# A change to a kernel

A Trainium2 kernel in Tile for eight cores. Each change is traced through the code before it is run; then its result is given, and at the end why.

## The inputs

From the reference program:

~~~python
kernel_name = 'mk_seq_postln_d1_jaxref_r8_63c4c4'
~~~

The reference program's inputs, by name, type and shape, before any split over the cores:

~~~text
L0_attn_x: bfloat16 [32, 256, 128]
L0_attn_W_kv: bfloat16 [128, 32]
L0_attn_g_kv: bfloat16 [32]
L0_attn_W_kdec: bfloat16 [32, 128]
L0_attn_W_vdec: bfloat16 [32, 128]
L0_attn_W_q: bfloat16 [128, 64]
L0_attn_W_qdec: bfloat16 [64, 128]
L0_attn_W_krope: bfloat16 [128, 512]
L0_attn_W_qrope: bfloat16 [64, 512]
L0_attn_W_o: bfloat16 [128, 128]
L0_ffn_gate_w: bfloat16 [8, 128]
L0_ffn_w1: bfloat16 [8, 128, 512]
L0_ffn_b1: bfloat16 [8, 512]
L0_ffn_w2: bfloat16 [8, 512, 128]
L0_ffn_b2: bfloat16 [8, 128]
~~~

## The kernel

This version passes the check below.

~~~python
import contextlib
import numpy as np
import concourse.bass as bass
import concourse.tile as tile
from concourse import mybir
AF = mybir.ActivationFunctionType
ALU = mybir.AluOpType
AX = mybir.AxisListType
F32 = mybir.dt.float32
BF = mybir.dt.bfloat16
H16 = mybir.dt.float16
I32 = mybir.dt.int32
ET = mybir.EngineType
NB = 4
T = 256
D = 128
NH = 16
E = 8
HID = 512
NT = 8
SCALE = 1.0 / np.sqrt(np.float32(40.0))
Z_LO = 2.0 ** -80
Z_HI = 2.0 ** 80
F16_LIM = 4.0e9
def input_shard_spec():
    return {"L0_attn_x": (("core_a", "core_b", "hbm"), None, None)}
FILL = 6
def run(gen):
    for _ in gen:
        pass
def _tables():
    inv = 1.0 / 10000.0 ** (np.arange(0, 32, 2, dtype=np.float32) / 32)
    fr = np.outer(np.arange(T, dtype=np.float32), inv).astype(np.float32)
    c, s = np.cos(fr).T, np.sin(fr).T
    cos = np.tile(np.concatenate([c, c], 0), (4, 1))
    sin = np.tile(np.concatenate([-s, s], 0), (4, 1))
    rows = np.arange(128)
    jm = np.stack([((rows % 32) // 8 == j) for j in range(4)], 1).astype(np.float32)
    tri = np.where(np.arange(256)[None, :] <= rows[:, None], 0.0, -1.0e30)
    tri2 = np.where(np.arange(256)[None, :] <= rows[:, None] + 128, 0.0, -1.0e30)
    tab = np.concatenate([cos, sin], 1).astype(np.float16)
    return tab, jm, np.concatenate([tri, tri2], 1).astype(np.float32)
def kernel(tc, ins, outs):
    nc = tc.nc
    V, A, G, P, S = nc.vector, nc.scalar, nc.gpsimd, nc.tensor, nc.sync
    out = outs[0]
    i_ = {k.replace("L0_attn_", "").replace("L0_ffn_", ""): v for k, v in ins.items()}
    tab_np, jm_np, tri_np = _tables()
    tab_d = nc.inline_tensor(tab_np, name="rope_tab")
    jm_d = nc.inline_tensor(jm_np, name="jm_tab")
    tri_d = nc.inline_tensor(tri_np, name="tri_tab")
    with (
        tc.tile_pool(name="const", bufs=1) as cp,
        tc.tile_pool(name="work", bufs=3) as wp,
        tc.tile_pool(name="pt", bufs=6) as ptp,
        tc.tile_pool(name="psS", bufs=2, space=bass.MemoryType.PSUM) as psS,
        tc.tile_pool(name="psM", bufs=3, space=bass.MemoryType.PSUM) as psM,
        tc.tile_pool(name="psV", bufs=1, space=bass.MemoryType.PSUM) as psV,
        contextlib.ExitStack() as order,
    ):
        order.enter_context(tc.manual_schedule(engines={ET.PE, ET.Activation, ET.DVE}))
        pool_order = contextlib.ExitStack()
        pool_order.enter_context(tc.manual_schedule(engines={ET.Pool}))
        def const(shape, dt, name):
            return cp.tile(shape, dt, name=name)
        one1 = const([128, 1], F32, "one1")
        V.memset(one1[:], 1.0)
        dmy = const([128, 1], F32, "dmy")
        eyb = const([128, 128], BF, "eyb")
        V.memset(eyb[:], 1.0)
        G.affine_select(out=eyb[:], in_=eyb[:], pattern=[[1, 128]], compare_op=ALU.is_equal, fill=0.0, base=0, channel_multiplier=-1)
        eyh = const([128, 128], H16, "eyh")
        V.tensor_copy(out=eyh[:], in_=eyb[:])
        mhalf = const([128, 2], F32, "mhalf")
        V.memset(mhalf[:], -0.5)
        wz = const([128, 512], BF, "wz")
        V.memset(wz[:], 0.0)
        wt = psV.tile([128, 512], F32, name="pv")
        def warm(n):
            for _ in range(n):
                P.matmul(wt[:], lhsT=wz[:, 0:128], rhs=wz[:], start=True, stop=True)
        warm(5)
        xs = [const([128, 2, D], BF, f"xs{b}") for b in range(NB)]
        xv = i_["x"].rearrange("b (h p) d -> b p h d", p=128)
        tab = const([128, 512], H16, "tab")
        jm = const([128, 4], F32, "jm")
        wq = const([128, 128], BF, "wq")
        wkv = const([128, 32], BF, "wkv")
        wkr = const([128, 512], BF, "wkr")
        wqr = const([128, 512], BF, "wqr")
        wqd = const([128, 128], BF, "wqd")
        wkd = const([32, 256], BF, "wkd")
        gkv = const([32, 1], BF, "gkv")
        wo = const([128, 128], BF, "wo")
        gw = const([8, 128], BF, "gw")
        b2 = const([8, 128], BF, "b2")
        w1 = const([128, E, HID], BF, "w1")
        w1b = const([128, E, HID], BF, "w1b")
        w2 = const([128, E, 4, D], BF, "w2")
        V.memset(wq[:, 64:128], 0.0)
        V.memset(wqr[64:128, :], 0.0)
        G.memset(wqd[64:128, :], 0.0)
        S.dma_start(out=xs[0][:], in_=xv[0])
        A.dma_start(out=wq[:, 0:64], in_=i_["W_q"][:, :])
        A.dma_start(out=wkr[:], in_=i_["W_krope"][:, :])
        S.dma_start(out=tab[:], in_=tab_d[:, :])
        A.dma_start(out=wqr[0:64, :], in_=i_["W_qrope"][:, :])
        S.dma_start(out=wkv[:], in_=i_["W_kv"][:, :])
        S.dma_start(out=gkv[:], in_=i_["g_kv"].rearrange("(c o) -> c o", o=1))
        S.dma_start(out=wkd[:, 0:128], in_=i_["W_kdec"][:, :])
        S.dma_start(out=wkd[:, 128:256], in_=i_["W_vdec"][:, :])
        S.dma_start(out=wqd[0:64, :], in_=i_["W_qdec"][:, :])
        S.dma_start(out=jm[:], in_=jm_d[:, :])
        A.activation(out=dmy[:], in_=one1[:], func=AF.Exp)
        for b in range(1, NB):
            S.dma_start(out=xs[b][:], in_=xv[b])
        S.dma_start(out=wo[:], in_=i_["W_o"][:, :])
        S.dma_start(out=gw[:], in_=i_["gate_w"][:, :])
        S.dma_start(out=b2[:], in_=i_["b2"][:, :])
        zro_d = nc.inline_tensor(np.zeros((1, E * HID // 2), np.float32), name="zero_row")
        S.dma_start(out=w1b[0:1, :, :].bitcast(F32), in_=zro_d.rearrange("o (e h) -> o e h", e=E))
        w1row = i_["w1"][:, 0:1, :].rearrange("e o h -> o e h")
        for g in range(2):
            es = slice(4 * g, 4 * g + 4)
            S.dma_start(out=w1[1:128, es, :], in_=i_["w1"][es, 1:128, :].rearrange("e d h -> d e h"))
            S.dma_start(out=w1[0:1, es, :], in_=i_["b1"][es].rearrange("(o e) h -> o e h", o=1))
            S.dma_start(out=w1b[1:128, es, :], in_=w1row[:, es, :].broadcast_to([127, 4, HID]))
            S.dma_start(out=w2[:, es, :, :], in_=i_["w2"][es].rearrange("e (c p) d -> p e c d", p=128))
        wkrot = const([128, 16, 2, 16], BF, "wkrot")
        wqrot = const([128, 16, 2, 16], BF, "wqrot")
        for src, rot, eng in ((wkr, wkrot, A), (wqr, wqrot, G)):
            sr = src.rearrange("p (n h d) -> p n h d", n=16, h=2)
            for h in range(2):
                if eng is A:
                    A.copy(out=rot[:, :, h, :], in_=sr[:, :, 1 - h, :])
                else:
                    G.tensor_copy(out=rot[:, :, h, :], in_=sr[:, :, 1 - h, :])
        wk_p = wkr.rearrange("p (j c) -> p j c", j=4)
        wq_p = wqr.rearrange("p (j c) -> p j c", j=4)
        wk_r = wkrot[:].rearrange("p (j i) h d -> p j (i h d)", j=4)
        wq_r = wqrot[:].rearrange("p (j i) h d -> p j (i h d)", j=4)
        gkf = const([32, 1], F32, "gkf")
        G.tensor_scalar(out=gkf[:], in0=gkv[:], scalar1=float(np.sqrt(32.0)), scalar2=None, op0=ALU.mult)
        wkd2 = const([32, 256], BF, "wkd2")
        G.tensor_scalar(out=wkd2[:, 0:128].rearrange("p (i j d) -> p i j d", i=4, j=4), in0=wkd[:, 0:128].rearrange("p (j i d) -> p i j d", i=4, j=4), scalar1=gkf[:, 0:1], scalar2=None, op0=ALU.mult)
        G.tensor_scalar(out=wkd2[:, 128:256], in0=wkd[:, 128:256], scalar1=gkf[:, 0:1], scalar2=None, op0=ALU.mult)
        wqd2 = const([128, 128], BF, "wqd2")
        G.tensor_copy(out=wqd2[:].rearrange("p (i j d) -> p i j d", i=4, j=4), in_=wqd.rearrange("p (j i d) -> p i j d", i=4, j=4))
        xT = [const([128, T], BF, f"xT{b}") for b in range(NB)]
        Va = [const([128, 2, NH, 9], BF, f"Va{b}") for b in range(NB)]
        kvnT = [const([32, T], H16, f"kvnT{b}") for b in range(NB)]
        on = [const([128, 2, NH, 8], BF, f"on{b}") for b in range(NB)]
        zall = const([128, NB, 2, NH], F32, "zall")
        x1 = [const([128, 2, D], H16, f"x1{b}") for b in range(NB)]
        x1T = [const([128, T], H16, f"x1T{b}") for b in range(NB)]
        GRP = ((0,), (1,), (2,), (3,))
        where = {b: (c, 2 * i) for c, bs in enumerate(GRP) for i, b in enumerate(bs)}
        Gt = [const([128, 2 * len(bs), E], F32, f"Gt{c}") for c, bs in enumerate(GRP)]
        GT = [const([8, 256 * len(bs)], BF, f"GT{c}") for c, bs in enumerate(GRP)]
        lg = [const([128, 2 * len(bs), E], F32, f"lg{c}") for c, bs in enumerate(GRP)]
        acc = [const([128, 2, D], F32, f"acc{b}") for b in range(NB)]
        for b in range(NB):
            G.memset(Va[b][:, :, :, 8:9], 1.0)
        def prep(b):
            st = state[b] = {}
            pt = psM.tile([128, 512], BF, name="m")
            for t in range(2):
                P.transpose(pt[:, 128 * t:128 * t + 128], xs[b][:, t, :], eyb[:])
            A.copy(out=xT[b][:], in_=pt[:, 0:256])
            yield
            st["qcT"] = q_prep(b, H16, wp)
            pk = psM.tile([128, 512], F32, name="m")
            for t in range(2):
                P.matmul(pk[:, 32 * t:32 * t + 32], lhsT=xT[b][:, 128 * t:128 * t + 128], rhs=wkv[:], start=True, stop=True)
            ms = wp.tile([128, 2], F32, name="ms")
            kv = wp.tile([128, 2, 32], F32, name="kv")
            sqj = wp.tile([128, 2, 32], F32, name="sqj")
            for t in range(2):
                A.activation(out=sqj[:, t, :], in_=pk[:, 32 * t:32 * t + 32], func=AF.Square, accum_out=ms[:, t:t + 1])
            A.copy(out=kv[:].rearrange("p t c -> p (t c)"), in_=pk[:, 0:64])
            yield
            rs = wp.tile([128, 2], F32, name="rs")
            G.tensor_scalar(out=ms[:], in0=ms[:], scalar1=32e-6, scalar2=None, op0=ALU.add)
            G.tensor_tensor(out=rs[:], in0=ms[:], in1=mhalf[:], op=ALU.pow)
            kvn = wp.tile([128, 2, 32], H16, name="kvn")
            G.tensor_tensor(out=kvn[:], in0=kv[:], in1=rs[:].unsqueeze(2).broadcast_to([128, 2, 32]), op=ALU.mult)
            yield
            yield
            pt = psM.tile([128, 512], H16, name="m")
            for t in range(2):
                P.transpose(pt[0:32, 128 * t:128 * t + 128], kvn[:, t, :], eyh[:])
            A.copy(out=kvnT[b][:], in_=pt[0:32, 0:256])
            yield
            st["QKc"], st["KcM"] = content(b, H16, wp, st["qcT"])
            yield
            pv = psM.tile([128, 512], F32, name="m")
            for t in range(2):
                P.matmul(pv[:, 128 * t:128 * t + 128], lhsT=kvnT[b][:, 128 * t:128 * t + 128], rhs=wkd2[:, 128:256], start=True, stop=True)
            A.copy(out=Va[b][:, :, :, 0:8], in_=pv[:, 0:256].rearrange("p (t h d) -> p t h d", t=2, h=NH))
        def q_prep(b, dt, pool):
            pq = psM.tile([128, 512], F32, name="m")
            P.matmul(pq[:, 0:256], lhsT=wq[:], rhs=xT[b][:], start=True, stop=True)
            qcT = pool.tile([128, T], dt, name="qcT")
            A.copy(out=qcT[:], in_=pq[:, 0:256])
            return qcT
        def content(b, dt, pool, qcT):
            pc = psM.tile([128, 512], F32, name="m")
            P.matmul(pc[:, 0:256], lhsT=wqd2[:], rhs=qcT[:], start=True, stop=True)
            P.matmul(pc[:, 256:512], lhsT=wkd2[:, 0:128], rhs=kvnT[b][:], start=True, stop=True)
            QKc = pool.tile([128, 512], dt, name="QKc")
            A.copy(out=QKc[:], in_=pc[:])
            KcM = pool.tile([128, 4, T], dt, name="KcM")
            for j in range(4):
                V.tensor_scalar(out=KcM[:, j, :], in0=QKc[:, 256:512], scalar1=jm[:, j:j + 1], scalar2=None, op0=ALU.mult)
            return QKc, KcM
        def rope_part(b, j, n, ra, qcT):
            wp_, wr_, rhs = ((wk_p, wk_r, xT[b]), (wq_p, wq_r, qcT))[n]
            p = psM.tile([128, 512], F32, name="m")
            P.matmul(p[:, 0:256], lhsT=wp_[:, j], rhs=rhs[:], start=True, stop=True)
            P.matmul(p[:, 256:512], lhsT=wr_[:, j], rhs=rhs[:], start=True, stop=True)
            V.tensor_tensor(out=ra[:, n, :, :].rearrange("p a t -> p (a t)"), in0=p[:], in1=tab[:], op=ALU.mult)
        def rope_add(kq, ra):
            V.tensor_tensor(out=kq[:], in0=ra[:, :, 0, :], in1=ra[:, :, 1, :], op=ALU.add)
        def rope(b, j, dt, pool, qcT):
            ra = pool.tile([128, 2, 2, T], dt, name="ra")
            for n in range(2):
                rope_part(b, j, n, ra, qcT)
            kq = pool.tile([128, 2, T], dt, name="kq")
            rope_add(kq, ra)
            return kq
        def finish_batch(b, po):
            rz = wp.tile([128, 2, NH], F32, name="rz")
            V.tensor_copy(out=zall[:, b, :, :], in_=po[:, :, :, 8])
            V.reciprocal(out=rz[:], in_=zall[:, b, :, :])
            V.tensor_tensor(out=on[b][:], in0=po[:, :, :, 0:8], in1=rz[:].unsqueeze(3).broadcast_to([128, 2, NH, 8]), op=ALU.mult)
            yield
            yield
        def new_po():
            pvt = psV.tile([128, 512], F32, name="pv")
            return pvt[:, 0:288].rearrange("p (q h d) -> p q h d", q=2, h=NH)
        state = {}
        steps = [(b, j) for b in range(NB) for j in range(4)]
        kqs, sts, pts, pos_ = {}, {}, {}, {}
        def scores(g):
            b, j, ip = g // 8, (g // 2) % 4, g % 2
            kq, QKc, KcM = kqs[g // 2], state[b]["QKc"], state[b]["KcM"]
            st = psS.tile([128, 2, 512], F32, name="S")
            for (k0, q0, n, c0) in ((0, 0, 256, 0), (128, 128, 128, 256)):
                for kk, qq, first in ((kq[:, 0, :], kq[:, 1, :], True), (KcM[:, j, :], QKc[:, 0:256], False)):
                    for u in range(2):
                        r = slice(32 * (2 * ip + u), 32 * (2 * ip + u) + 32)
                        P.matmul(st[:, u, c0:c0 + n], lhsT=kk[r, k0:k0 + 128], rhs=qq[r, q0:q0 + n], start=first, stop=not first)
            for _ in range(FILL):
                P.matmul(st[:, 0, 384:512], lhsT=eyb[:], rhs=eyb[:], start=True, stop=True)
            sts[g] = st
        def softmax_exp(g):
            st = sts.pop(g)
            pt = ptp.tile([128, 2, 3, 128], BF, name="PT")
            A.activation(out=pt[:].rearrange("p u a q -> p u (a q)"), in_=st[:, :, 0:384], func=AF.Exp, scale=float(SCALE))
            dg = pt[:, :, 0:3:2, :]
            G.affine_select(out=dg, in_=dg, pattern=[[0, 2], [0, 2], [1, 128]], compare_op=ALU.is_ge, fill=0.0, base=0, channel_multiplier=-1)
            pts[g] = pt
        def values(g):
            b, j, ip = g // 8, (g // 2) % 4, g % 2
            if g % 8 == 0:
                pos_[b] = new_po()
            pt, po = pts.pop(g), pos_[b]
            for u in range(2):
                h = 4 * j + 2 * ip + u
                P.matmul(po[:, 0, h, :], lhsT=pt[:, u, 0, :], rhs=Va[b][:, 0, h, :], start=True, stop=True)
                P.matmul(po[:, 1, h, :], lhsT=pt[:, u, 1, :], rhs=Va[b][:, 0, h, :], start=True, stop=False)
                P.matmul(po[:, 1, h, :], lhsT=pt[:, u, 2, :], rhs=Va[b][:, 1, h, :], start=False, stop=True)
        def attn_slow(b, sp, tri):
            qcT = q_prep(b, BF, sp)
            QKc, KcM = content(b, BF, sp, qcT)
            po = new_po()
            for j in range(4):
                kq = rope(b, j, BF, sp, qcT)
                for i in range(4):
                    h = 4 * j + i
                    r = slice(32 * i, 32 * i + 32)
                    for q in range(2):
                        n = 128 * (q + 1)
                        sps = psM.tile([128, 512], F32, name="m")
                        qs = slice(128 * q, 128 * q + 128)
                        P.matmul(sps[:, 0:n], lhsT=kq[r, 1, qs], rhs=kq[r, 0, 0:n], start=True, stop=False)
                        P.matmul(sps[:, 0:n], lhsT=QKc[r, qs], rhs=KcM[r, j, 0:n], start=False, stop=True)
                        sm = sp.tile([128, 256], F32, name="sm")
                        V.tensor_tensor(out=sm[:, 0:n], in0=sps[:, 0:n], in1=tri[:, 256 * q:256 * q + n], op=ALU.add)
                        mx = sp.tile([128, 1], F32, name="mx")
                        V.tensor_reduce(out=mx[:], in_=sm[:, 0:n], op=ALU.max, axis=AX.X)
                        V.tensor_scalar(out=sm[:, 0:n], in0=sm[:, 0:n], scalar1=mx[:, 0:1], scalar2=None, op0=ALU.subtract)
                        pe = sp.tile([128, 256], BF, name="pe")
                        A.activation(out=pe[:, 0:n], in_=sm[:, 0:n], func=AF.Exp, scale=float(SCALE))
                        ptt = psM.tile([128, 512], BF, name="m")
                        for c in range(q + 1):
                            P.transpose(ptt[:, 128 * c:128 * c + 128], pe[:, 128 * c:128 * c + 128], eyb[:])
                        pts = sp.tile([128, 256], BF, name="pts")
                        V.tensor_copy(out=pts[:, 0:n], in_=ptt[:, 0:n])
                        for c in range(q + 1):
                            P.matmul(po[:, q, h, :], lhsT=pts[:, 128 * c:128 * c + 128], rhs=Va[b][:, c, h, :], start=(c == 0), stop=(c == q))
            run(finish_batch(b, po))
        def layernorm(src, dst):
            st = wp.tile([128, 2, 6], F32, name="bst")
            mv = wp.tile([128, 2, 2], F32, name="bmv")
            for t in range(2):
                V.bn_stats(out=st[:, t, :], in_=src[:, t, :])
            for t in range(2):
                V.bn_aggr(out=mv[:, t, :], in_=st[:, t, :])
            yield
            rs = wp.tile([128, 2], F32, name="brs")
            ve = wp.tile([128, 2], F32, name="bve")
            G.tensor_scalar(out=ve[:], in0=mv[:, :, 1], scalar1=1e-5, scalar2=None, op0=ALU.add)
            G.tensor_tensor(out=rs[:], in0=ve[:], in1=mhalf[:], op=ALU.pow)
            yield
            yield
            for t in range(2):
                V.tensor_scalar(out=dst[:, t, :], in0=src[:, t, :], scalar1=mv[:, t, 0:1], scalar2=rs[:, t:t + 1], op0=ALU.subtract, op1=ALU.mult)
        def post(b):
            c, o = where[b]
            pt = psM.tile([128, 512], BF, name="m")
            for t in range(2):
                P.transpose(pt[:, 128 * t:128 * t + 128], on[b][:, t, :, :].rearrange("p h d -> p (h d)"), eyb[:])
            oT = wp.tile([128, 256], BF, name="oT")
            A.copy(out=oT[:], in_=pt[:, 0:256])
            yield
            pa = psM.tile([128, 512], F32, name="m")
            for t in range(2):
                P.matmul(pa[:, 128 * t:128 * t + 128], lhsT=xT[b][:, 128 * t:128 * t + 128], rhs=eyb[:], start=True, stop=False)
                P.matmul(pa[:, 128 * t:128 * t + 128], lhsT=oT[:, 128 * t:128 * t + 128], rhs=wo[:], start=False, stop=True)
            r = wp.tile([128, 2, D], F32, name="r")
            A.copy(out=r[:].rearrange("p t d -> p (t d)"), in_=pa[:, 0:256])
            yield
            yield from layernorm(r[:], x1[b][:])
            yield
            px = psM.tile([128, 512], H16, name="m")
            for t in range(2):
                P.transpose(px[:, 128 * t:128 * t + 128], x1[b][:, t, :], eyh[:])
            A.copy(out=x1T[b][:], in_=px[:, 0:256])
            G.memset(x1T[b][0:1, :], 1.0)
            yield
            pg = psM.tile([128, 512], F32, name="m")
            for t in range(2):
                P.matmul(pg[:, 8 * t:8 * t + 8], lhsT=x1T[b][:, 128 * t:128 * t + 128], rhs=gwT[:], start=True, stop=True)
            V.tensor_copy(out=lg[c][:, o:o + 2, :].rearrange("p t e -> p (t e)"), in_=pg[:, 0:16])
            yield
        def gates(c):
            nt = 2 * len(GRP[c])
            top = wp.tile([128, nt, 8], F32, name="top")
            for t in range(nt):
                V.max(out=top[:, t, :], in_=lg[c][:, t, :])
            ls = wp.tile([128, nt, E], F32, name="ls")
            V.tensor_tensor(out=ls[:], in0=lg[c][:], in1=top[:, :, 0:1].broadcast_to([128, nt, E]), op=ALU.subtract)
            mk = wp.tile([128, nt, E], F32, name="mk")
            V.tensor_tensor(out=mk[:], in0=lg[c][:], in1=top[:, :, 1:2].broadcast_to([128, nt, E]), op=ALU.is_ge)
            yield
            th = wp.tile([128, nt, E], F32, name="th")
            A.activation(out=th[:], in_=ls[:], func=AF.Tanh, scale=0.5)
            yield
            yield
            num = wp.tile([128, nt, E], F32, name="num")
            V.tensor_scalar(out=num[:], in0=th[:], scalar1=1.0, scalar2=None, op0=ALU.add)
            den = wp.tile([128, nt, E], F32, name="den")
            V.tensor_scalar(out=den[:], in0=th[:], scalar1=-1.0, scalar2=1.0, op0=ALU.mult, op1=ALU.add)
            V.reciprocal(out=den[:], in_=den[:])
            ex = wp.tile([128, nt, E], F32, name="ex")
            V.tensor_tensor(out=ex[:], in0=num[:], in1=den[:], op=ALU.mult)
            me = wp.tile([128, nt, E], F32, name="me")
            V.tensor_tensor(out=me[:], in0=mk[:], in1=ex[:], op=ALU.mult)
            s8 = wp.tile([128, nt], F32, name="s8")
            V.tensor_reduce(out=s8[:], in_=ex[:], op=ALU.add, axis=AX.X)
            s2 = wp.tile([128, nt], F32, name="s2")
            V.tensor_reduce(out=s2[:], in_=me[:], op=ALU.add, axis=AX.X)
            dn = wp.tile([128, nt], F32, name="dn")
            V.scalar_tensor_tensor(out=dn[:], in0=s8[:], scalar=1e-9, in1=s2[:], op0=ALU.mult, op1=ALU.add)
            rc = wp.tile([128, nt], F32, name="rc")
            V.reciprocal(out=rc[:], in_=dn[:])
            V.tensor_tensor(out=Gt[c][:], in0=me[:], in1=rc[:].unsqueeze(2).broadcast_to([128, nt, E]), op=ALU.mult)
            gb = wp.tile([128, nt, E], BF, name="gb")
            G.tensor_copy(out=gb[:], in_=Gt[c][:])
            yield
            yield
            pgt = psM.tile([128, 512], BF, name="m")
            for t in range(nt):
                P.transpose(pgt[0:8, 128 * t:128 * t + 128], gb[:, t, :], eyb[:])
            A.copy(out=GT[c][:], in_=pgt[0:8, 0:128 * nt])
            yield
            for b in GRP[c]:
                o = 128 * where[b][1]
                pb = psM.tile([128, 512], F32, name="m")
                for t in range(2):
                    P.matmul(pb[:, 128 * t:128 * t + 128], lhsT=GT[c][:, o + 128 * t:o + 128 * t + 128], rhs=b2[:], start=True, stop=True)
                V.tensor_tensor(out=acc[b][:], in0=pb[:, 0:256].rearrange("p (t d) -> p t d", t=2), in1=x1[b][:], op=ALU.add)
            yield
        phs, hTs = {}, {}
        def ffn_up(n):
            b, e = n // 8, n % 8
            ph = psS.tile([128, 2, 512], F32, name="S")
            for k in range(4):
                P.matmul(ph[:, k // 2, 256 * (k % 2):256 * (k % 2) + 256], lhsT=w1p[e][:, 128 * k:128 * k + 128], rhs=x1T[b][:], start=True, stop=True)
            phs[n] = ph
        def ffn_gelu(n, pool):
            ph = phs.pop(n)
            hT = pool.tile([128, 4, 256], BF, name="hT")
            A.activation(out=hT[:].rearrange("p k t -> p (k t)"), in_=ph[:].rearrange("p k t -> p (k t)"), func=AF.Gelu)
            hTs[n] = hT
        def ffn_down(n):
            b, e = n // 8, n % 8
            c, o = where[b]
            hT = hTs.pop(n)
            py = psM.tile([128, 512], F32, name="m")
            for t in range(2):
                for k in range(4):
                    P.matmul(py[:, 128 * t:128 * t + 128], lhsT=hT[:, k, 128 * t:128 * t + 128], rhs=w2[:, e, k, :], start=(k == 0), stop=(k == 3))
            for t in range(2):
                V.scalar_tensor_tensor(out=acc[b][:, t, :], in0=py[:, 128 * t:128 * t + 128], scalar=Gt[c][:, o + t, e:e + 1], in1=acc[b][:, t, :], op0=ALU.mult, op1=ALU.add)
        ov = out.rearrange("(r c) (h p) d -> c h p r d", r=8, p=128)
        nsend = [0]
        def send(b, carry=None):
            w = 256 if carry is None else 258
            nsend[0] += 1
            fin = const([128, w], BF, f"fin{nsend[0]}")
            yield from layernorm(acc[b][:], fin[:, 0:256].rearrange("p (t d) -> p t d", t=2))
            if carry is not None:
                V.tensor_copy(out=fin[:, 256:258], in_=carry[:].broadcast_to([128, 2]))
            every = const([128, 8, w], BF, f"every{nsend[0]}")
            with tc.collective(replica_groups=[list(range(8))], shared_outs=[every[:]], sems=1) as cc:
                (recv,) = cc.sems
                inc = cc.remote_dma_broadcast_einops(every[:], fin[:], remote_sem=recv, repeat="R p f -> S p R f")
                cc.wait_inc(recv, inc, acquire=[every[:]])
            for h in range(2):
                S.dma_start(out=ov[b, h], in_=every[:, :, 128 * h:128 * h + 128])
            if carry is not None:
                for _ in range(5):
                    yield
                yield from chip_flag(every)
        gwT = const([128, 8], H16, "gwT")
        w1p = [const([128, HID], BF, f"w1p{e}") for e in range(E)]
        def late_consts():
            gw2 = const([8, 128], F32, "gw2")
            G.tensor_copy(out=gw2[:], in_=gw[:])
            gw3 = const([8, 128], H16, "gw3")
            G.tensor_scalar(out=gw3[:], in0=gw2[:], scalar1=gw2[:, 0:1], scalar2=None, op0=ALU.subtract)
            yield
            pgw = psM.tile([128, 512], H16, name="m")
            P.transpose(pgw[:, 0:8], gw3[:], eyh[0:8, 0:8])
            A.copy(out=gwT[:], in_=pgw[:, 0:8])
            yield
        def make_w1p(e):
            V.tensor_tensor(out=w1p[e][:], in0=w1[:, e, :], in1=w1b[:, e, :], op=ALU.subtract)
        ss = const([128, 8], F32, "ss")
        okt = const([128, 130], F32, "okt")
        def guard():
            sq = const([128, 512], F32, "sq")
            onesf = const([128, 128], F32, "onesf")
            V.memset(onesf[:], 1.0)
            V.memset(ss[:], 0.0)
            for b in range(NB):
                A.activation(out=sq[:, 0:256], in_=xs[b][:].rearrange("p a b -> p (a b)"), func=AF.Square, accum_out=ss[:, b:b + 1])
                yield
            A.activation(out=sq[:], in_=wkr[:], func=AF.Square, accum_out=ss[:, 4:5])
            yield
            A.activation(out=sq[:, 0:64], in_=wq[:, 0:64], func=AF.Square, accum_out=ss[:, 5:6])
            A.activation(out=sq[0:64, :], in_=wqr[0:64, :], func=AF.Square, accum_out=ss[0:64, 6:7])
            yield
            A.activation(out=sq[0:64, 0:128], in_=wqd[0:64, :], func=AF.Square, accum_out=ss[0:64, 7:8])
            yield
            psg = psM.tile([128, 512], F32, name="m")
            P.matmul(psg[:, 0:8], lhsT=onesf[:], rhs=ss[:], start=True, stop=True)
            fr = const([128, 8], F32, "fr")
            V.tensor_copy(out=fr[:], in_=psg[:, 0:8])
            xx = const([128, 2], F32, "xx")
            V.tensor_reduce(out=xx[:, 0:1], in_=ss[:, 0:4], op=ALU.add, axis=AX.X)
            V.tensor_tensor(out=xx[:, 1:2], in0=fr[:, 6:7], in1=fr[:, 7:8], op=ALU.add)
            V.tensor_scalar(out=fr[:, 4:6], in0=fr[:, 4:6], scalar1=xx[:, 0:1], scalar2=2.0, op0=ALU.mult, op1=ALU.mult)
            V.tensor_tensor(out=fr[:, 5:6], in0=fr[:, 5:6], in1=xx[:, 1:2], op=ALU.mult)
            V.tensor_scalar(out=okt[:, 128:130], in0=fr[:, 4:6], scalar1=F16_LIM, scalar2=None, op0=ALU.is_le)
        okb = const([128, 1], BF, "okb")
        def flags():
            t1 = wp.tile([128, 128], F32, name="t1")
            zf = zall[:].rearrange("p b a h -> p (b a h)")
            V.tensor_scalar(out=t1[:], in0=zf, scalar1=Z_LO, scalar2=None, op0=ALU.is_ge)
            V.scalar_tensor_tensor(out=okt[:, 0:128], in0=zf, scalar=Z_HI, in1=t1[:], op0=ALU.is_le, op1=ALU.mult)
            okr = wp.tile([128, 1], F32, name="okr")
            V.tensor_reduce(out=okr[:], in_=okt[:], op=ALU.add, axis=AX.X)
            V.tensor_scalar(out=okb[:], in0=okr[:], scalar1=130.0, scalar2=None, op0=ALU.is_equal)
        def chip_flag(every):
            cnt = wp.tile([128, 1], F32, name="cnt")
            V.tensor_reduce(out=cnt[:], in_=every[:, :, 256], op=ALU.add, axis=AX.X)
            yield
            pf = psM.tile([128, 512], F32, name="m")
            P.matmul(pf[0:1, 0:1], lhsT=cnt[:], rhs=one1[:], start=True, stop=True)
            V.tensor_scalar(out=flag[:], in0=pf[0:1, 0:1], scalar1=1024.0, scalar2=None, op0=ALU.not_equal)
        def after_attention(b):
            yield from finish_batch(b, pos_[b])
            yield from post(b)
            if b == GRP[where[b][0]][-1]:
                yield from gates(where[b][0])
        flag = const([1, 1], I32, "flag")
        live = []
        def advance():
            for g in list(live):
                if next(g, True):
                    live.remove(g)
        ras = {}
        def rope_slot(s_, n):
            if s_ >= len(steps):
                return
            b, j = steps[s_]
            if n == 0:
                ras[s_] = wp.tile([128, 2, 2, T], H16, name="ra")
            rope_part(b, j, n, ras[s_], state[b]["qcT"])
            if n == 1:
                kqs[s_] = wp.tile([128, 2, T], H16, name="kq")
                rope_add(kqs[s_], ras[s_])
        g0 = prep(0)
        next(g0)
        warm(1)
        next(g0)
        warm(1)
        rope_slot(0, 0)
        warm(1)
        rope_slot(0, 1)
        warm(2)
        next(g0)
        next(g0)
        next(g0)
        warm(2)
        rope_slot(1, 0)
        next(g0)
        warm(3)
        rope_slot(1, 1)
        for _ in g0:
            pass
        warm(3)
        scores(0)
        NG = 8 * NB
        LAG = 2
        for g in range(NG):
            b = g // 8
            if g % 8 == 0 and b + 1 < NB:
                live.append(prep(b + 1))
            if g == 9:
                live.append(late_consts())
            if g == 12:
                live.append(guard())
            softmax_exp(g)
            advance()
            if g + 1 < NG:
                scores(g + 1)
            rope_slot(g // 2 + 2, g % 2)
            if g >= LAG:
                values(g - LAG)
                if (g - LAG) % 8 == 7:
                    live.append(after_attention((g - LAG) // 8))
            if g in (20, 24, 28):
                make_w1p((g - 20) // 4)
        pool_order.close()
        def expert_slots(n0, n1, pool, extra):
            ffn_up(n0)
            for n in range(n0, n1):
                ffn_gelu(n, pool)
                extra(n)
                if n + 1 < n1:
                    ffn_up(n + 1)
                if n > n0:
                    ffn_down(n - 1)
            ffn_down(n1 - 1)
        def extra_slot(n):
            if n + 3 < E:
                make_w1p(n + 3)
            if n < LAG:
                values(NG - LAG + n)
                if n == LAG - 1:
                    live.append(after_attention(NB - 1))
            if n == LAG + 3:
                flags()
            if n in (9, 18, 25):
                b = {9: 0, 18: 1, 25: 2}[n]
                live.append(send(b, okb if b == 1 else None))
            advance()
        expert_slots(0, 32, wp, extra_slot)
        live.append(send(3))
        while live:
            advance()
        bad = nc.values_load(flag[0:1, 0:1], min_val=0, max_val=1)
        with tc.If(bad != 0):
            with tc.tile_pool(name="slow", bufs=1) as sp:
                tri = sp.tile([128, 512], F32, name="tri")
                S.dma_start(out=tri[:], in_=tri_d[:, :])
                for b in range(NB):
                    attn_slow(b, sp, tri)
                    run(post(b))
                for c in range(len(GRP)):
                    run(gates(c))
                expert_slots(0, 32, sp, lambda n: None)
                for b in range(NB):
                    run(send(b))
~~~

## The check

Each version is built for the chip and then run in the instruction-level simulator with its race detector on. The run must end, and the outputs must be finite and agree with the reference within bounds. A version can fail by a data race, a semaphore race, a deadlock, NaN or inf, wrong values, a read of memory that it has not written, or a refusal by the build. The simulator fills memory that was never written with NaN and refuses most reads of bytes that still belong to an earlier tile. Tile gives a tile its slot at its first write; tiles of one tag take their slots in the order in which the code first writes them, while other ready work may be reordered; a deadlock over slots is found when the kernel is built. The race detector takes semaphore waits and drains, with what follows from them, as order. Queue order serves between TensorE's matmuls and transposes, except in the row-tile case below; on another engine it does not order a compute instruction's write after an earlier compute instruction's read, whatever the distance. It also counts as data races, when nothing orders them, two engines on one PSUM bank and 32-partition quadrant, reads included; two matmuls from different row tiles of one tiling mode into one bank and quadrant; and two Pool instructions in which different Q7 cores both read or both write the same 16 partitions, the cores being counted from each operand's start partition. A wait on an engine's compute instruction covers its earlier compute instructions. Most reads of SBUF or PSUM bytes last written under another tensor's name are refused, padding included.

## Change 1, to the kernel above

~~~diff
--- before.py
+++ after.py
@@ -24,7 +24,7 @@
 F16_LIM = 4.0e9
 def input_shard_spec():
     return {"L0_attn_x": (("core_a", "core_b", "hbm"), None, None)}
-FILL = 6
+FILL = 2
 def run(gen):
     for _ in gen:
         pass
@@ -241,22 +241,22 @@
         state = {}
         steps = [(b, j) for b in range(NB) for j in range(4)]
         kqs, sts, pts, pos_ = {}, {}, {}, {}
-        def scores(g):
-            b, j, ip = g // 8, (g // 2) % 4, g % 2
-            kq, QKc, KcM = kqs[g // 2], state[b]["QKc"], state[b]["KcM"]
-            st = psS.tile([128, 2, 512], F32, name="S")
+        def scores(st):
+            b, j = steps[st]
+            kq, QKc, KcM = kqs[st], state[b]["QKc"], state[b]["KcM"]
+            S2 = [psS.tile([128, 2, 512], F32, name="S") for _ in range(2)]
+            sts[2 * st], sts[2 * st + 1] = S2
             for (k0, q0, n, c0) in ((0, 0, 256, 0), (128, 128, 128, 256)):
                 for kk, qq, first in ((kq[:, 0, :], kq[:, 1, :], True), (KcM[:, j, :], QKc[:, 0:256], False)):
-                    for u in range(2):
-                        r = slice(32 * (2 * ip + u), 32 * (2 * ip + u) + 32)
-                        P.matmul(st[:, u, c0:c0 + n], lhsT=kk[r, k0:k0 + 128], rhs=qq[r, q0:q0 + n], start=first, stop=not first)
+                    for i in range(4):
+                        r = slice(32 * i, 32 * i + 32)
+                        P.matmul(S2[i // 2][:, i % 2, c0:c0 + n], lhsT=kk[r, k0:k0 + 128], rhs=qq[r, q0:q0 + n], start=first, stop=not first)
             for _ in range(FILL):
-                P.matmul(st[:, 0, 384:512], lhsT=eyb[:], rhs=eyb[:], start=True, stop=True)
-            sts[g] = st
+                P.matmul(S2[0][:, 0, 384:512], lhsT=eyb[:], rhs=eyb[:], start=True, stop=True)
         def softmax_exp(g):
-            st = sts.pop(g)
+            sc = sts.pop(g)
             pt = ptp.tile([128, 2, 3, 128], BF, name="PT")
-            A.activation(out=pt[:].rearrange("p u a q -> p u (a q)"), in_=st[:, :, 0:384], func=AF.Exp, scale=float(SCALE))
+            A.activation(out=pt[:].rearrange("p u a q -> p u (a q)"), in_=sc[:, :, 0:384], func=AF.Exp, scale=float(SCALE))
             dg = pt[:, :, 0:3:2, :]
             G.affine_select(out=dg, in_=dg, pattern=[[0, 2], [0, 2], [1, 128]], compare_op=ALU.is_ge, fill=0.0, base=0, channel_multiplier=-1)
             pts[g] = pt
@@ -534,27 +534,30 @@
             pass
         warm(3)
         scores(0)
-        NG = 8 * NB
-        LAG = 2
-        for g in range(NG):
-            b = g // 8
-            if g % 8 == 0 and b + 1 < NB:
-                live.append(prep(b + 1))
-            if g == 9:
+        NS = len(steps)
+        for st in range(NS):
+            b, j = steps[st]
+            if st == 0 or (j == 3 and b + 2 < NB):
+                live.append(prep(b + 1 if st == 0 else b + 2))
+            if st == 4:
                 live.append(late_consts())
-            if g == 12:
+            if st == 6:
                 live.append(guard())
-            softmax_exp(g)
+            softmax_exp(2 * st)
             advance()
-            if g + 1 < NG:
-                scores(g + 1)
-            rope_slot(g // 2 + 2, g % 2)
-            if g >= LAG:
-                values(g - LAG)
-                if (g - LAG) % 8 == 7:
-                    live.append(after_attention((g - LAG) // 8))
-            if g in (20, 24, 28):
-                make_w1p((g - 20) // 4)
+            rope_slot(st + 2, 0)
+            if st:
+                values(2 * st - 2)
+                values(2 * st - 1)
+                if j == 0:
+                    live.append(after_attention(b - 1))
+            softmax_exp(2 * st + 1)
+            advance()
+            rope_slot(st + 2, 1)
+            if st + 1 < NS:
+                scores(st + 1)
+            if st in (9, 11, 13):
+                make_w1p((st - 9) // 2)
         pool_order.close()
         def expert_slots(n0, n1, pool, extra):
             ffn_up(n0)
@@ -569,11 +572,11 @@
         def extra_slot(n):
             if n + 3 < E:
                 make_w1p(n + 3)
-            if n < LAG:
-                values(NG - LAG + n)
-                if n == LAG - 1:
-                    live.append(after_attention(NB - 1))
-            if n == LAG + 3:
+            if n == 0:
+                values(2 * NS - 2)
+                values(2 * NS - 1)
+                live.append(after_attention(NB - 1))
+            if n == 4:
                 flags()
             if n in (9, 18, 25):
                 b = {9: 0, 18: 1, 25: 2}[n]
@@ -593,6 +596,6 @@
                     run(post(b))
                 for c in range(len(GRP)):
                     run(gates(c))
-                expert_slots(0, 32, sp, lambda n: None)
+                expert_slots(0, 32, wp, lambda n: None)
                 for b in range(NB):
                     run(send(b))
~~~

### Trace

1. The hunks in order.
 - `FILL = 6` becomes 2: fewer filler matmuls into the psS bank.
 - `scores` takes a step index, allocates two `S` tiles (psS, bufs 2, two banks each), interleaves four row tiles and places the filler in `S2[0]`. `softmax_exp` renames a local.
 - The main loop runs over 16 steps, with two exps and two advances each. It moves `prep`, `values`, `after_attention`, `rope_slot`, `late_consts`, `guard` and `make_w1p`.
 - `extra_slot` does both trailing `values` at n=0 and `flags()` at n=4.
 - The slow path's `hT` comes from `wp` instead of `sp`.

2. FILL. The filler writes `S2[0][:, 0, 384:512]`. The exp reads `sc[:, :, 0:384]`, so nothing reads those columns. `start=True` clears the bits of the whole bank, but both groups of that bank have ended by then. Fewer fillers change time only. In `S2[1]`, columns 384:512 are not written by this step and are not read either. Closed.

3. Banks in `scores`. Is a bank written by two row tiles of one mode? Row tile i writes `S2[i // 2][:, i % 2, ...]`. Each u spans 512 fp32, which is 2 KiB, one bank.
 - i=0 and i=1 take the two banks of `S2[0]`; i=2 and i=3 take the two of `S2[1]`. The four row tiles have four separate banks.
 - On the next step two tiles are again taken from two slots. Whichever slot each receives, the old contents must first be released by an exp on ScalarE that waited for the older matmuls, so a new row tile cannot overlap an old one there.
 - The filler is a 128-row matmul, so it is another tiling mode than the 32-row ones. The race rule names row tiles of one mode. It stands three matmuls after the last write of its bank (i=0), further away than the single one before.

4. Accumulation bits. Per bank the order is: first into 0:256, second added into 0:256, first into 256:384 with `start=True`, second added there. By the Trainium skill's PSUM page the third clears the bits of the whole bank but not the data. The 0:256 group is already complete, since the c0 loop is outermost. No group loses a partial sum. Columns 0:384 are all written before the exp. Closed.

5. psS slots. `scores(st + 1)` needs both slots. Is a reader of either slot issued later than that? In trip st the text order is `softmax_exp(2 * st)`, then `softmax_exp(2 * st + 1)`, then `scores(st + 1)`. Both reads precede it. On st=0, `scores(0)` fills both slots, exps 0 and 1 read them, and `scores(1)` follows. On st=15 no scores are issued, and `ffn_up(0)` takes a slot released by exp 30. The PE queue therefore waits on ScalarE work that precedes it in the program. ScalarE work between the exps (`A.copy` in `prep`) waits on PE matmuls also written earlier. There is no cycle. The cost is less overlap.

6. Names. `sts[2 * st], sts[2 * st + 1] = S2` matches the pops by g. The loop variable `st` is at kernel scope; `scores`, `prep` and `layernorm` keep their own locals, and `chip_flag` and `ffn_up` do not use it. `NG` and `LAG` are gone; their printed uses in `extra_slot` are replaced. `values` still takes g. Both tiles carry `name="S"`, as `ph` does, so they share the tag.

7. `prep` timing. A `prep` takes seven `next` calls: `qcT` is set in the 2nd, `QKc` and `KcM` in the 6th, `Va` in the 7th.
 - prep(1) is appended at st=0: calls 1,2 in st 0, 3,4 in st 1, 5,6 in st 2, 7 in st 3. `rope_slot(4, 0)` runs in st 2 after call 5, so `qcT` exists. `scores(4)` is at the end of st 3, after call 6. `values(8)` is in st 5, after call 7.
 - prep(2) is appended at st=3 (`j == 3 and b + 2 < NB`): call 5 precedes `rope_slot(8, 0)` in st 6, call 6 is in st 5, and `scores(8)` is in st 7.
 - prep(3) is appended at st=7: `rope_slot(12, 0)` is in st 10, `scores(12)` in st 11. At st=11, b+2=4 adds nothing. All four batches are prepared once.

8. Buffers in `wp` (bufs 3). Does a fourth `qcT`, `QKc` or `KcM` wait on a reader written later? QKc of batch 3 is written in st 9; QKc of batch 0 was last read by `scores(3)` in st 2. `kq[st+2]` is written in trip st while `kq[st+1]` awaits its scores; `kq[st-1]`, whose slot is reused, was read two trips ago. `ra` is consumed within its trip. Closed.

9. PT tiles (bufs 6). At exp 2st the live ones are 2st-2, 2st-1 and 2st. Both old ones are consumed before exp 2st+1. At most three are live.

10. The single `pv` slot. Can `new_po` for batch b precede the reads of batch b-1? At st=4, `values(6)` and `values(7)` run, then `after_attention(0)` is appended. The second `advance()` of st 4 executes `finish_batch`'s three VectorE ops. `values(8)`, which opens a new po, comes in st 5. The same holds at st 8 and 12. Batch 3: `values(30)`, `values(31)` and the append are at n=0, and the `advance()` at the end of `extra_slot` reads po. `wt`'s last warm precedes `scores(0)`, before po of batch 0 in st 1. Closed.

11. Late consumers. `after_attention` takes 18 calls (2 + 8 + 7 yields, then the end).
 - Batch 0 gets 23 by the end of st 15, before `ffn_up(0)`.
 - Batch 1 gets 15, and ends at n=2, before `ffn_up(8)` at n=7.
 - Batch 2 gets 7, and ends at n=10, before `ffn_up(16)` at n=15.
 - Batch 3 starts at n=0 and ends at n=17, before `ffn_up(24)` at n=23.

 `gwT` is written by the second call of `late_consts` in st 4; batch 0's gate matmul comes several trips later. `make_w1p` covers 0, 1, 2 at st 9, 11, 13 and 3 to 7 from n=0, each before its `ffn_up`.

12. `flags()` at n=4. Are `zall` and `okt` complete? zall of batch 3 is written in the advance of n=0. `guard`, appended at st=6, takes eight calls and ends in st 9, writing `okt[:, 128:130]`. `okb` is then ready before `send(1, okb)` at n=18. Closed.

13. psM. Each `m` tile in `prep`, `post`, `gates`, `rope_part` and `guard` is written and read before the next yield, so interleaving by two advances per trip never leaves one open across another. Three slots suffice.

14. Slow path. `hT` of `wp` has the shape and dtype already held there by the fast path, so `wp` does not grow and `sp` shrinks. `post` and `gates` already take `wp` tiles in that block, and fast-path `hT` tiles are all read before it. No unwritten read arises.

15. Forecast. The riskiest new access is `scores(st + 1)` writing both psS slots at once. It is closed by `softmax_exp(2 * st + 1)` standing before it, and by `S2[i // 2][:, i % 2, ...]`, which gives each row tile its own bank. No fault was found in the other places; the version should pass.

Verdict before the run: it passes the check (chance of passing: 90 in 100).

### Result

The version passed the check.

## Why change 1 passed

A near version deadlocked:

~~~text
concourse.bass_interp.DeadlockException: Deadlock detected!
Tile hT_4765 (needed by I-4766, InstActivation from kernel.py::404) is waiting for a slot of tag 'hT' (without tag= or offset=, a tile's tag is its name) of pool 'slow' (bufs=1); all of that tag's slots are held by hT_4759.
If the tiles on a line above must be live at the same time, raise bufs= for their tag or give some of them another tag.
Core 0, ins I-4767, InstMatmult from kernel.py::399 deadlocked waiting for instruction I-4766, InstActivation from kernel.py::404 to complete in instruction I-4767
[cut]
~~~

From that version to this one (the hunks that bear on the fault; one other is left out):

~~~diff
--- before.py
+++ after.py
@@ -54,5 +54,5 @@
         tc.tile_pool(name="work", bufs=3) as wp,
         tc.tile_pool(name="pt", bufs=6) as ptp,
-        tc.tile_pool(name="psS", bufs=1, space=bass.MemoryType.PSUM) as psS,
+        tc.tile_pool(name="psS", bufs=2, space=bass.MemoryType.PSUM) as psS,
         tc.tile_pool(name="psM", bufs=3, space=bass.MemoryType.PSUM) as psM,
         tc.tile_pool(name="psV", bufs=1, space=bass.MemoryType.PSUM) as psV,
@@ -242,19 +242,20 @@
         steps = [(b, j) for b in range(NB) for j in range(4)]
         kqs, sts, pts, pos_ = {}, {}, {}, {}
-        SS = psS.tile([128, 4, 512], F32, name="S")
         def scores(st):
             b, j = steps[st]
             kq, QKc, KcM = kqs[st], state[b]["QKc"], state[b]["KcM"]
+            S2 = [psS.tile([128, 2, 512], F32, name="S") for _ in range(2)]
+            sts[2 * st], sts[2 * st + 1] = S2
             for (k0, q0, n, c0) in ((0, 0, 256, 0), (128, 128, 128, 256)):
                 for kk, qq, first in ((kq[:, 0, :], kq[:, 1, :], True), (KcM[:, j, :], QKc[:, 0:256], False)):
                     for i in range(4):
                         r = slice(32 * i, 32 * i + 32)
-                        P.matmul(SS[:, i, c0:c0 + n], lhsT=kk[r, k0:k0 + 128], rhs=qq[r, q0:q0 + n], start=first, stop=not first)
+                        P.matmul(S2[i // 2][:, i % 2, c0:c0 + n], lhsT=kk[r, k0:k0 + 128], rhs=qq[r, q0:q0 + n], start=first, stop=not first)
             for _ in range(FILL):
-                P.matmul(SS[:, 0, 384:512], lhsT=eyb[:], rhs=eyb[:], start=True, stop=True)
+                P.matmul(S2[0][:, 0, 384:512], lhsT=eyb[:], rhs=eyb[:], start=True, stop=True)
         def softmax_exp(g):
-            ip = g % 2
+            sc = sts.pop(g)
             pt = ptp.tile([128, 2, 3, 128], BF, name="PT")
-            A.activation(out=pt[:].rearrange("p u a q -> p u (a q)"), in_=SS[:, 2 * ip:2 * ip + 2, 0:384], func=AF.Exp, scale=float(SCALE))
+            A.activation(out=pt[:].rearrange("p u a q -> p u (a q)"), in_=sc[:, :, 0:384], func=AF.Exp, scale=float(SCALE))
             dg = pt[:, :, 0:3:2, :]
             G.affine_select(out=dg, in_=dg, pattern=[[0, 2], [0, 2], [1, 128]], compare_op=ALU.is_ge, fill=0.0, base=0, channel_multiplier=-1)
@@ -395,5 +396,5 @@
         def ffn_up(n):
             b, e = n // 8, n % 8
-            ph = SS[:, 2 * (n % 2):2 * (n % 2) + 2, :]
+            ph = psS.tile([128, 2, 512], F32, name="S")
             for k in range(4):
                 P.matmul(ph[:, k // 2, 256 * (k % 2):256 * (k % 2) + 256], lhsT=w1p[e][:, 128 * k:128 * k + 128], rhs=x1T[b][:], start=True, stop=True)
@@ -596,5 +597,5 @@
                 for c in range(len(GRP)):
                     run(gates(c))
-                expert_slots(0, 32, sp, lambda n: None)
+                expert_slots(0, 32, wp, lambda n: None)
                 for b in range(NB):
                     run(send(b))
~~~

The easiest break is in the slow path's `expert_slots`, where `ffn_gelu(n, pool)` and `ffn_up(n + 1)` stand before `ffn_down(n - 1)`. Two `hT` tiles are therefore live at once.

In the near version `hT` came from `sp` (bufs=1). By the message, `hT_4765`, needed by I-4766, waits for the slot held by `hT_4759`, and the matmul I-4767 waits for I-4766. By the code's order the holder is likely expert 0's tile. Only `ffn_down(0)` releases it, and that stands behind `ffn_up(2)`, likely I-4767, on the TensorE queue, which is under `manual_schedule`. The cycle is gelu(1), then `ffn_down(0)`, then `ffn_up(2)`, then gelu(1) again. The last edge appears with all `ph` views cut from the one tile `SS`. Why a write of the other half waits for gelu(1) is not printed.

This version opens that cycle twice. `ph = psS.tile([128, 2, 512], F32, name="S")` gives each expert its own tile, so `ffn_up(2)` needs only gelu(0)'s release. `expert_slots(0, 32, wp, lambda n: None)` gives three slots for two live tiles. The first kernel passed with `sp` and separate `ph` tiles, so one `hT` slot suffices there. `wp` with the single `SS` was not run in the slow path.

In `scores`, the two `S` tiles fit because both exps of a step precede `scores(st + 1)`.

On a chip. No chip run of this version is shown, and a pass in the simulator leaves that open.

The trace in hindsight. The forecast was right. Step 5 decided it: both exps of a step precede the next `scores`, and `ffn_up` takes its own `S` slot. The recounts hold: 7 `prep` calls; 18 `after_attention` calls, with 23, 15 and 7 advances available by the end of st 15 (batch 0 needs only 18 of its 23); 8 `guard` calls.

The gap is step 14. It checked the shape, space and earlier reads of `hT` in `wp`, but did not count live `hT` tiles against slots: two live, three in `wp`, one in `sp`. The near version hung there, so the reasons close that risk only in part.

The pass settles, for the checker, step 3's filler after the row-tile matmuls.

To carry over. When a software-pipelined loop's tiles change pool or are merged into one tile, count the tiles live at each allocation, and follow the in-order queue from the blocked write to the instruction that frees its slot.
